# A change to a kernel

A Trainium2 kernel in Tile for eight cores. Each change is traced through the code before it is run; then its result is given, and at the end why.

## The inputs

From the reference program:

~~~python
kernel_name = 'mk_recurrent_d1_jaxref_r8_0b3c7f'
~~~

The reference program's inputs, by name, type and shape, before any split over the cores:

~~~text
L0_attn_hidden_states: bfloat16 [2, 1024, 512]
L0_attn_Wq: bfloat16 [4096, 512]
L0_attn_Wk: bfloat16 [1024, 512]
L0_attn_Wv: bfloat16 [1024, 512]
L0_attn_Wo: bfloat16 [512, 4096]
L0_attn_Wg: bfloat16 [4096, 512]
L0_attn_Win: bfloat16 [32, 512]
L0_attn_dt_bias: bfloat16 [32]
L0_attn_A_log_bias: bfloat16 [32]
L0_attn_gnorm_w: bfloat16 [128]
L0_ffn_gate: bfloat16 [8, 16]
L0_ffn_kernel: bfloat16 [512, 512]
L0_ffn_bias: bfloat16 [512]
L0_ffn_lora_A: bfloat16 [16, 32, 512]
L0_ffn_lora_B: bfloat16 [16, 512, 32]
L0_ffn_lora_A_shared: bfloat16 [32, 512]
L0_ffn_lora_B_shared: bfloat16 [512, 32]
~~~

## The kernel

This version passes the check below.

~~~python
import numpy as np
import ml_dtypes
from concourse import bass, mybir
BF = mybir.dt.bfloat16
F32 = mybir.dt.float32
F16 = mybir.dt.float16
ACT = mybir.ActivationFunctionType
ALU = mybir.AluOpType
ALL = ("core_a", "core_b", "hbm")
GROUPS = [list(range(8))]
def input_shard_spec():
    return {
        "L0_attn_Wq": (ALL, None),
        "L0_attn_Wk": (ALL, None),
        "L0_attn_Wv": (ALL, None),
        "L0_attn_Wg": (ALL, None),
        "L0_attn_Win": (ALL, None),
        "L0_attn_Wo": (None, ALL),
        "L0_attn_dt_bias": (ALL,),
        "L0_attn_A_log_bias": (ALL,),
        "L0_ffn_kernel": (None, ALL),
        "L0_ffn_bias": (ALL,),
        "L0_ffn_lora_B": (None, ALL, None),
        "L0_ffn_lora_B_shared": (ALL, None),
    }
def bf(a):
    return np.asarray(a, np.float32).astype(ml_dtypes.bfloat16)
def rope_tables():
    inv = 1.0 / 10000.0 ** (np.arange(0, 128, 2, dtype=np.float32) / 128)
    ang = np.arange(1024, dtype=np.float32)[:, None] * inv
    cos = np.concatenate([np.cos(ang)] * 2, -1).T
    sin = np.concatenate([-np.sin(ang), np.sin(ang)], -1).T
    return np.ascontiguousarray(cos), np.ascontiguousarray(sin)
def kernel(tc, ins, outs):
    from contextlib import ExitStack
    with ExitStack() as es:
        build(tc, {k: v for k, v in ins.items()}, outs[0], es)
PIECES = [(0, 4), (4, 4), (8, 4), (12, 2), (14, 1), (15, 1)]
def build(tc, ins, out, es):
    nc = tc.nc
    V, A, P, T, S = nc.vector, nc.scalar, nc.gpsimd, nc.tensor, nc.sync
    g = {k[3:]: v for k, v in ins.items()}
    x = g["attn_hidden_states"]
    pid = nc.sync.partition_id()
    ii = np.arange(128)
    cos_np, sin_np = rope_tables()
    c_id = nc.inline_tensor(bf(np.eye(128)), "c_id")
    c_tri = nc.inline_tensor((ii[:, None] <= ii[None, :]).astype(np.float32), "c_tri")
    c_trs = nc.inline_tensor((ii[:, None] > ii[None, :]).astype(np.float32), "c_trs")
    c_neg = nc.inline_tensor(bf(np.where(ii[:, None] > ii[None, :], -1e30, 0.0)), "c_neg")
    c_cos = nc.inline_tensor(cos_np, "c_cos")
    c_sin = nc.inline_tensor(sin_np, "c_sin")
    rr0 = np.zeros((128, 4, 128), np.float32)
    ll0 = np.zeros((128, 2, 128), np.float32)
    ll0[0:3] = 1.0
    for r in range(3, 23):
        rr0[r, (r - 3) % 4] = 1.0
    for r in range(1, 64):
        ll0[22 + r, 0, r] = 1.0
        ll0[22 + r, 1, 64 + r] = 1.0
        for half in range(2):
            rr0[22 + r, :, 64 * half : 64 * half + r] = -1e30
    ll0[86, 0, 64:] = 1.0
    rr0[86, :, 0:64] = -1e30
    c_rr = nc.inline_tensor(bf(rr0.reshape(128, 512)), "c_rr")
    c_ll = nc.inline_tensor(bf(ll0.reshape(128, 256)), "c_ll")
    sel = np.zeros((16, 4, 128), np.float32)
    for kt in range(4):
        for p in range(128):
            sel[4 * kt + p // 32, kt, p] = 1.0
    c_sel = nc.inline_tensor(bf(sel.reshape(16, 512)), "c_sel")
    dl = (ii[:, None] % 32 == np.arange(32)[None, :]).astype(np.float32)
    c_dl = nc.inline_tensor(bf(dl), "c_dl")
    const = es.enter_context(tc.tile_pool(name="const", bufs=1))
    work = es.enter_context(tc.tile_pool(name="work", bufs=2))
    ps = es.enter_context(tc.tile_pool(name="ps", bufs=1, space=bass.MemoryType.PSUM))
    dram = es.enter_context(tc.tile_pool(name="dram", bufs=1, space=bass.MemoryType.DRAM))
    def ct(shape, dt, name, tag=None, bufs=1):
        return const.tile(shape, dt, name=name, tag=tag or name, bufs=bufs)
    def wt(shape, dt, name, bufs=2):
        return work.tile(shape, dt, name=name, tag=name, bufs=bufs)
    def pt(tag, shape=(128, 512), dt=F32):
        if tag == "pa":
            rot[0] += 1
            tag = f"pa{rot[0] % 4}"
        return ps.tile(list(shape), dt, name=tag, tag=tag, bufs=1)
    rot = [0]
    def load(eng, name, src, shape, dt=BF, tag=None, bufs=1):
        t = ct(shape, dt, name, tag, bufs)
        eng.dma_start(out=t[:], in_=src)
        return t
    ET = mybir.EngineType
    es.enter_context(tc.manual_schedule(engines={ET.PE, ET.Activation, ET.DVE, ET.Pool, ET.SP}))
    xt = ct([128, 2, 512], BF, "xt")
    for b in range(2):
        S.dma_start(out=xt[:, b, :], in_=x[b, bass.ds(pid * 128, 128), :])
    ident = load(A, "ident", c_id[:, :], [128, 128])
    win_n = load(A, "win_n", g["attn_Win"][:, :], [4, 512])
    al_b = load(A, "al_b", g["attn_A_log_bias"][None, :].broadcast_to((128, 4)), [128, 4])
    wk_n = load(A, "wk_n", g["attn_Wk"][:, :], [128, 512])
    dtb_b = load(A, "dtb_b", g["attn_dt_bias"][None, :].broadcast_to((128, 4)), [128, 4])
    wq_n = load(S, "wq_n", g["attn_Wq"].rearrange("(h p) k -> p h k", p=128), [128, 4, 512], tag="t4", bufs=4)
    cosT = ct([128, 1024], F32, "cosT")
    sinT = ct([128, 1024], F32, "sinT")
    S.dma_start(out=cosT[0:64, 0:512], in_=c_cos[0:64, 0:512])
    S.dma_start(out=sinT[0:64, 0:512], in_=c_sin[0:64, 0:512])
    llc = load(S, "llc", c_ll[:, :].rearrange("r (s j) -> r s j", s=2), [128, 2, 128])
    rrc = load(S, "rrc", c_rr[:, :].rearrange("r (h i) -> r h i", h=4), [128, 4, 128])
    tri = load(S, "tri", c_tri[:, :], [128, 128], F32)
    trs = load(S, "trs", c_trs[:, :], [128, 128], F32)
    neg = load(S, "neg", c_neg[:, :], [128, 128])
    wv_n = load(S, "wv_n", g["attn_Wv"][:, :], [128, 512])
    A.add_instruction(mybir.InstLoadActFuncSet(act_func_set_id=6, name=nc.get_next_instruction_name(), engine=ET.Activation))
    mhalf = ct([128, 4], F32, "mhalf")
    V.memset(mhalf[:], -0.5)
    ones_f = ct([128, 128], F32, "ones_f")
    V.memset(ones_f[:], 1.0)
    ones_b = ct([128, 1], BF, "ones_b")
    V.memset(ones_b[:], 1.0)
    LL = ct([128, 2, 16, 128], BF, "LL")
    RR = ct([128, 2, 4, 8, 128], BF, "RR")
    idh = ct([128, 128], F16, "idh")
    V.tensor_copy(out=idh[:], in_=ident[:])
    wqT = ct([128, 4, 512], BF, "wqT")
    wgT = ct([128, 4, 512], BF, "wgT")
    wkT = ct([128, 4, 128], BF, "wkT")
    wvT = ct([128, 4, 128], BF, "wvT")
    wiT = ct([128, 4, 4], BF, "wiT")
    woT = ct([128, 4, 512], BF, "woT")
    def tr_small(dst, src_w, cp=A.copy):
        tp = pt("pa", (128, 512), BF)
        for k in range(4):
            T.transpose(out=tp[:, k * 128 : (k + 1) * 128], in_=src_w[:, k * 128 : (k + 1) * 128], identity=ident[:])
        cp(out=dst[:].rearrange("p k d -> p (k d)"), in_=tp[:])
    def tr_big(dst, src_w, k, eng, tag="pa"):
        tp = pt(tag, (128, 512), BF)
        for h in range(4):
            T.transpose(out=tp[:, h * 128 : (h + 1) * 128], in_=src_w[:, h, k * 128 : (k + 1) * 128], identity=ident[:])
        (A.copy if eng is A else V.tensor_copy)(out=dst[:, k, :], in_=tp[:])
    xna = [ct([128, 8, 4, 128], F16, f"xna{b}") for b in range(2)]
    mine = [ct([128, 4, 128], F16, f"mine{b}") for b in range(2)]
    st = ct([128, 2, 6], F32, "st")
    mv = ct([128, 2, 2], F32, "mv")
    rs = ct([128, 2], F32, "rs")
    xn = ct([128, 2, 512], F16, "xn")
    vr = ct([128, 2], F32, "vr")
    def var(b):
        V.bn_aggr(out=mv[:, b], in_=st[:, b])
        V.tensor_scalar(out=vr[:, b : b + 1], in0=mv[:, b, 1:2], scalar1=1e-5, scalar2=None, op0=ALU.add)
        P.tensor_tensor(out=rs[:, b : b + 1], in0=vr[:, b : b + 1], in1=mhalf[:, 0:1], op=ALU.pow)
    def norm(b):
        V.tensor_scalar(out=xn[:, b], in0=xt[:, b, :], scalar1=mv[:, b, 0:1], scalar2=rs[:, b : b + 1], op0=ALU.subtract, op1=ALU.mult)
        tp = pt("pa", (128, 512), F16)
        for k in range(4):
            T.transpose(out=tp[:, k * 128 : (k + 1) * 128], in_=xn[:, b, k * 128 : (k + 1) * 128], identity=idh[:])
        return tp
    def own(b, tp):
        V.tensor_copy(out=mine[b][:].rearrange("p k t -> p (k t)"), in_=tp[:])
    def spin(n):
        wp = pt("psY")
        for i in range(n):
            T.matmul(out=wp[:], lhsT=ident[:], rhs=wk_n[:], start=True, stop=True)
    with tc.collective(replica_groups=GROUPS, shared_outs=[t[:] for t in xna], sems=2) as cc:
        tp = pt("pa", (128, 4, 4), BF)
        for k in range(4):
            T.transpose(out=tp[:, k, :], in_=win_n[:, k * 128 : (k + 1) * 128], identity=ident[0:4, 0:4])
        A.copy(out=wiT[:], in_=tp[:])
        tr_small(wkT, wk_n)
        V.bn_stats(out=st[:, 0], in_=xt[:, 0, :])
        var(0)
        V.bn_stats(out=st[:, 1], in_=xt[:, 1, :])
        spin(4)
        tp0 = norm(0)
        var(1)
        own(0, tp0)
        expA = ct([128, 4], F32, "expA")
        A.activation(out=expA[:], in_=al_b[:], func=ACT.Exp)
        tr_big(wqT, wq_n, 0, A)
        own(1, norm(1))
        for b in range(2):
            inc = cc.remote_dma_broadcast_einops(xna[b][:], mine[b][:], remote_sem=cc.sems[b], repeat="R p k t -> S p R k t")
            cc.wait_inc(cc.sems[b], inc, acquire=[xna[b][:]])
    P.tensor_copy(out=cosT[64:128, 0:512], in_=cosT[0:64, 0:512])
    P.tensor_scalar(out=sinT[64:128, 0:512], in0=sinT[0:64, 0:512], scalar1=-1.0, scalar2=None, op0=ALU.mult)
    wg_n = ct([128, 4, 512], BF, "wg_n", tag="t4", bufs=4)
    V.tensor_copy(out=wg_n[0:1, 0, 0:1], in_=mine[1][0:1, 0, 0:1])
    S.dma_start(out=wg_n[:], in_=g["attn_Wg"].rearrange("(h p) k -> p h k", p=128))
    gate_t = load(S, "gate_t", g["ffn_gate"].rearrange("s n -> n s"), [16, 8])
    selc = load(S, "selc", c_sel[:, :], [16, 512])
    dlt = load(S, "dlt", c_dl[:, :], [128, 32])
    la = load(S, "la", g["ffn_lora_A"].rearrange("n r i -> (n r) i").rearrange("(t p) i -> p t i", p=128), [128, 4, 512], tag="t4", bufs=4)
    gnw = load(S, "gnw", g["attn_gnorm_w"][:, None], [128, 1])
    wo_n = load(S, "wo_n", g["attn_Wo"].rearrange("(t p) k -> p t k", p=128), [128, 4, 512], tag="t4", bufs=4)
    lb = load(S, "lb", g["ffn_lora_B"].rearrange("n o r -> o n r"), [64, 16, 32])
    las = load(S, "las", g["ffn_lora_A_shared"][:, :], [32, 512])
    lbs = load(S, "lbs", g["ffn_lora_B_shared"][:, :], [64, 32])
    kern = load(S, "kern", g["ffn_kernel"].rearrange("(t p) o -> p t o", p=128), [128, 4, 64])
    fb_b = load(S, "fb_b", g["ffn_bias"][None, :].broadcast_to((128, 64)), [128, 64])
    idf = ct([128, 128], F32, "idf")
    V.tensor_copy(out=idf[:], in_=ident[:])
    for k in range(1, 4):
        tr_big(wqT, wq_n, k, V if k == 2 else A)
    spin(5)
    for b in range(2):
        V.tensor_copy(out=RR[:, b], in_=rrc[:].unsqueeze(2).broadcast_to((128, 4, 8, 128)))
    A.copy(out=LL[:, 0], in_=llc[:, 0, :].unsqueeze(1).broadcast_to((128, 16, 128)))
    P.tensor_copy(out=LL[:, 1], in_=llc[:, 1, :].unsqueeze(1).broadcast_to((128, 16, 128)))
    kT = ct([128, 2, 1024], F16, "kT")
    ktm = ct([128, 2, 8, 128], BF, "ktm")
    vtm = ct([128, 2, 8, 128], BF, "vtm")
    fsl = ct([128, 2, 8, 64], F32, "fsl")
    qT, sg = {}, {}
    def proj(wT, n0, Q):
        b, q = divmod(Q, 2)
        pp = pt("pa")
        for k in range(4):
            T.matmul(out=pp[:], lhsT=wT[:, k, n0 : n0 + 128], rhs=xna[b][:, 4 * q : 4 * q + 4, k, :], start=k == 0, stop=k == 3)
        return pp
    def rope(pp, cos, sin, dst):
        shape = list(pp.shape)
        held = {}
        def post(between=lambda: None, mid=lambda: None, eng=P):
            sw = wt([128, 512], F32, "sw", 3)
            flat = pp.rearrange("p n t -> p (n t)")
            A.copy(out=sw[0:64, :], in_=flat[64:128])
            between()
            A.copy(out=sw[64:128, :], in_=flat[0:64])
            mid()
            m1 = wt([128, 512], F32, "m1", 3)
            swv = sw[:].rearrange("p (n t) -> p n t", n=shape[1])
            m1v = m1[:].rearrange("p (n t) -> p n t", n=shape[1])
            V.tensor_tensor(out=m1v, in0=pp, in1=cos.unsqueeze(1).broadcast_to(shape), op=ALU.mult)
            eng.tensor_tensor(out=swv, in0=swv, in1=sin.unsqueeze(1).broadcast_to(shape), op=ALU.mult)
            held["x"] = (m1v, swv)
        def add(eng=V, t0=0, t1=shape[2]):
            m1v, swv = held["x"]
            eng.tensor_tensor(out=dst[:, :, t0:t1], in0=m1v[:, :, t0:t1], in1=swv[:, :, t0:t1], op=ALU.add)
        return post, add
    def do_v(Q):
        b, q = divmod(Q, 2)
        vp = pt("pa", (128, 4, 128))
        for j in range(4):
            for k in range(4):
                T.matmul(out=vp[:, j, :], lhsT=xna[b][:, 4 * q + j, k, :], rhs=wvT[:, k, :], start=k == 0, stop=k == 3)
        return (lambda: A.copy(out=vtm[:, b, 4 * q : 4 * q + 4, :], in_=vp[:])), None
    def do_k(Q):
        b, q = divmod(Q, 2)
        ts = slice(512 * q, 512 * q + 512)
        pp = proj(wkT, 0, Q)
        return rope(pp[:].unsqueeze(1), cosT[:, ts], sinT[:, ts], kT[:, b, ts].unsqueeze(1))
    def do_kt(Q):
        b, q = divmod(Q, 2)
        tp = pt("pa", (128, 512), F16)
        for j in range(4):
            c = 4 * q + j
            T.transpose(out=tp[:, j * 128 : (j + 1) * 128], in_=kT[:, b, c * 128 : (c + 1) * 128], identity=idh[:])
        return (lambda: A.copy(out=ktm[:, b, 4 * q : 4 * q + 4, :].rearrange("p c d -> p (c d)"), in_=tp[:])), None
    def proj_heads(wT, u):
        b, c = divmod(u, 8)
        pp = pt("pa", (128, 4, 128))
        for h in range(4):
            for k in range(4):
                T.matmul(out=pp[:, h, :], lhsT=wT[:, k, 128 * h : 128 * h + 128], rhs=xna[b][:, c, k, :], start=k == 0, stop=k == 3)
        return pp
    def do_q(u):
        c = u % 8
        qT[u] = ct([128, 4, 128], F16, f"qT{u}", tag="qT", bufs=4)
        ts = slice(128 * c, 128 * c + 128)
        return rope(proj_heads(wqT, u)[:], cosT[:, ts], sinT[:, ts], qT[u][:])
    def do_g(u):
        sg[u] = ct([128, 4, 128], BF, f"sg{u}", tag="sg", bufs=3)
        pp = proj_heads(wgT, u)
        def post():
            th = wt([128, 4, 128], BF, "th")
            A.activation(out=th[:], in_=pp[:], func=ACT.Tanh, scale=0.5)
            V.scalar_tensor_tensor(out=sg[u][:], in0=th[:], scalar=1.0, in1=pp[:], op0=ALU.add, op1=ALU.mult)
        return post, None
    def do_ffn(Q):
        b, q = divmod(Q, 2)
        fp = pt("pa", (128, 4, 64))
        for j in range(4):
            c = 4 * q + j
            for k in range(4):
                T.matmul(out=fp[:, j, :], lhsT=xna[b][:, c, k, :], rhs=weff[:, 4 * b + c // 2, k, :], start=k == 0, stop=k == 3)
        def post():
            fpre = wt([128, 4, 64], F32, "fpre", 1)
            V.tensor_tensor(out=fpre[:], in0=fp[:], in1=fb_b[:].unsqueeze(1).broadcast_to((128, 4, 64)), op=ALU.add)
            held["x"] = fpre
        def add():
            fpre = held["x"]
            fth = wt([128, 4, 64], F32, "fth", 1)
            A.activation(out=fth[:], in_=fpre[:], func=ACT.Tanh, scale=0.5)
            V.scalar_tensor_tensor(out=fsl[:, b, 4 * q : 4 * q + 4, :], in0=fth[:], scalar=1.0, in1=fpre[:], op0=ALU.add, op1=ALU.mult)
        held = {}
        return post, add
    state, Sm, qe, D, yps, ysqs, z1s, z2s, rstds, vws, parts, reds, fulls = ({} for _ in range(13))
    dt = ct([128, 2, 4, 8], F32, "dt")
    lnd = ct([128, 2, 4, 8], F32, "lnd")
    gg = ct([128, 2, 4, 8], F32, "gg")
    z = ct([128, 2, 4, 8], F32, "z")
    az = ct([128, 2, 4, 8], F32, "az")
    ggf = gg[:].rearrange("p b h c -> p b (h c)")
    rows = [ct([32, 9, 128], BF, f"rows{b}", tag="rows") for b in range(2)]
    dr = dram.tile([9, 64, 128], BF, name="dr", tag="dr")
    egb = [ct([128, 4, 1024], BF, f"egb{b}") for b in range(2)]
    wj = ct([128, 2, 4, 8], F32, "wj")
    dec = ct([128, 2, 4, 8], F32, "dec")
    def do_dt(b):
        dtp = pt("psS", (128, 8, 4))
        for c in range(8):
            for k in range(4):
                T.matmul(out=dtp[:, c, :], lhsT=xna[b][:, c, k, :], rhs=wiT[:, k, :], start=k == 0, stop=k == 3)
        V.tensor_tensor(out=z[:, b], in0=dtp[:].rearrange("p c h -> p h c"), in1=dtb_b[:].unsqueeze(2).broadcast_to((128, 4, 8)), op=ALU.add)
    def chain0(b):
        V.scalar_tensor_tensor(out=az[:, b], in0=z[:, b], scalar=-1.0, in1=z[:, b], op0=ALU.mult, op1=ALU.max)
        A.activation(out=az[:, b], in_=az[:, b], func=ACT.Exp, scale=-1.0)
    def chain1a(b):
        A.activation(out=az[:, b], in_=az[:, b], func=ACT.Ln, bias=1.0)
        V.scalar_tensor_tensor(out=dt[:, b], in0=z[:, b], scalar=0.0, in1=az[:, b], op0=ALU.max, op1=ALU.add)
        V.tensor_scalar(out=lnd[:, b], in0=dt[:, b], scalar1=1e-37, scalar2=None, op0=ALU.max)
        V.scalar_tensor_tensor(out=gg[:, b], in0=dt[:, b], scalar=-1.0, in1=expA[:].unsqueeze(2).broadcast_to((128, 4, 8)), op0=ALU.mult, op1=ALU.mult)
    def chain1b(b):
        A.activation(out=lnd[:, b], in_=lnd[:, b], func=ACT.Ln)
    gps, sdp = {}, {}
    def chain2a(b, tag):
        gp = gps[b] = pt(tag, (32, 2, 128))
        T.matmul(out=gp[:, 0, :], lhsT=ggf[:, b], rhs=tri[:], start=True, stop=True)
        T.matmul(out=gp[:, 1, :], lhsT=lnd[:, b].rearrange("p h c -> p (h c)"), rhs=idf[:], start=True, stop=True)
    def chain2b(b):
        gp, rw = gps[b], rows[b]
        r1 = wt([32, 2, 128], F32, "r1", 1)
        V.tensor_copy(out=rw[:, 0:7:6, :], in_=gp[:])
        V.tensor_tensor(out=r1[:], in0=gp[:], in1=rw[:, 0:7:6, :], op=ALU.subtract)
        V.tensor_copy(out=rw[:, 1:8:6, :], in_=r1[:])
        V.tensor_tensor(out=rw[:, 2, :], in0=r1[:, 0, :], in1=rw[:, 1, :], op=ALU.subtract)
        V.tensor_scalar(out=rw[:, 3:6, :], in0=rw[:, 0:3, :], scalar1=-1.0, scalar2=None, op0=ALU.mult)
        S.dma_start(out=dr[0:8, 32 * b : 32 * b + 32].rearrange("s r i -> r s i"), in_=rw[:, 0:8, :])
    def chain2c(b):
        A.activation(out=rows[b][:, 8, :], in_=gps[b][:, 0, :], func=ACT.Exp)
        S.dma_start(out=dr[8, 32 * b : 32 * b + 32], in_=rows[b][:, 8, :])
    def load_rows(b):
        rb = slice(32 * b, 32 * b + 32)
        S.dma_start(out=RR[0:3, b].rearrange("s h c i -> s (h c i)"), in_=dr[0:3, rb].rearrange("s r i -> s (r i)"))
        for half in range(2):
            S.dma_start(
                out=LL[3:23, half, 8 * b : 8 * b + 8].rearrange("r c i -> r (c i)"),
                in_=dr[3:8, rb].rearrange("s (h c) i -> s h (c i)", h=4),
            )
    def load_egb(Q):
        b, q = divmod(Q, 2)
        S.dma_start(
            out=egb[b][:, :, 512 * q : 512 * q + 512],
            in_=dr[8, 32 * b : 32 * b + 32].rearrange("(h c) i -> h (c i)", h=4)[:, 512 * q : 512 * q + 512].unsqueeze(0).broadcast_to((128, 4, 512)),
        )
    def chain3a(b, tag):
        sp = sdp[b] = pt(tag, (128, 3, 32))
        T.matmul(out=sp[:, 0, :], lhsT=trs[:], rhs=ggf[:, b], start=True, stop=True)
        T.matmul(out=sp[:, 1, :], lhsT=ones_f[:], rhs=ggf[:, b], start=True, stop=True)
    def chain3b(b):
        sp = sdp[b]
        A.activation(out=wj[:, b].rearrange("p h c -> p (h c)"), in_=sp[:, 0, :], func=ACT.Exp)
        A.activation(out=dec[:, b].rearrange("p h c -> p (h c)"), in_=sp[:, 1, :], func=ACT.Exp)
        V.tensor_tensor(out=wj[:, b], in0=wj[:, b], in1=dt[:, b], op=ALU.mult)
    def first_d():
        sp = sdp[0]
        T.matmul(out=sp[:, 2, :], lhsT=tri[:], rhs=ggf[:, 0], start=True, stop=True)
        dp = pt("psD", (128, 4, 128))
        for h in range(4):
            T.matmul(out=dp[:, h, :], lhsT=gg[:, 0, h, 0:1].broadcast_to((128, 128)), rhs=tri[:], start=True, stop=False)
            T.matmul(out=dp[:, h, :], lhsT=ident[:], rhs=neg[:], start=False, stop=True)
        bias = ct([128, 4], F32, "bias")
        V.tensor_tensor(out=bias[:], in0=lnd[:, 0, :, 0], in1=sp[:, 2, 0:32:8], op=ALU.subtract)
        def post():
            D[0] = wt([128, 4, 128], BF, "D")
            for h in range(4):
                A.activation(out=D[0][:, h, :], in_=dp[:, h, :], func=ACT.Exp, bias=bias[:, h : h + 1])
        return post
    gnf = ct([128, 1], F32, "gnf")
    def do_woT(h):
        tp = pt("pa", (128, 512), BF)
        for o in range(4):
            T.transpose(out=tp[:, o * 128 : (o + 1) * 128], in_=wo_n[:, o, h * 128 : (h + 1) * 128], identity=ident[:])
        if h % 2:
            V.tensor_scalar(out=woT[:, h, :], in0=tp[:], scalar1=gnf[:], scalar2=None, op0=ALU.mult)
        else:
            A.activation(out=woT[:, h, :], in_=tp[:], func=ACT.Copy, scale=gnf[:])
    gts = ct([128, 4, 8], BF, "gts")
    gm = ct([128, 4, 8, 32], BF, "gm")
    lbT = ct([128, 4, 64], BF, "lbT")
    lbsT = ct([32, 64], BF, "lbsT")
    ae = ct([128, 2, 512], BF, "ae")
    be = ct([128, 2, 64], BF, "be")
    base = ct([128, 4, 64], F32, "base")
    weff = ct([128, 8, 4, 64], BF, "weff")
    def ffn1(step):
        if step == 0:
            gtp = pt("psY", (128, 4, 8))
            for k in range(4):
                T.matmul(out=gtp[:, k, :], lhsT=selc[:, k * 128 : (k + 1) * 128], rhs=gate_t[:], start=True, stop=True)
            V.tensor_copy(out=gts[:], in_=gtp[:])
            return
        for k in range(2 * step - 2, 2 * step):
            P.tensor_tensor(
                out=gm[:, k], in0=gts[:, k, :].unsqueeze(2).broadcast_to((128, 8, 32)),
                in1=dlt[:].unsqueeze(1).broadcast_to((128, 8, 32)), op=ALU.mult,
            )
    def ffn1b():
        tp = pt("pa", (128, 4, 64), BF)
        for k in range(4):
            T.transpose(out=tp[:, k, :], in_=lb[:].rearrange("o n r -> o (n r)")[:, k * 128 : (k + 1) * 128], identity=ident[0:64, 0:64])
        A.copy(out=lbT[:], in_=tp[:])
        tp = pt("pa", (32, 64), BF)
        T.transpose(out=tp[:], in_=lbs[:], identity=ident[0:64, 0:64])
        A.copy(out=lbsT[:], in_=tp[:])
    def ffn2(m):
        if m < 2:
            pp = pt("pa")
            for k in range(4):
                T.matmul(out=pp[:], lhsT=gm[:, k, 4 * m : 4 * m + 4, :].rearrange("p s r -> p (s r)"), rhs=la[:, k, :], start=k == 0, stop=k == 3)
            A.copy(out=ae[:, m, :], in_=pp[:])
            pp = pt("pa", (128, 64))
            for k in range(4):
                T.matmul(out=pp[:], lhsT=gm[:, k, 4 * m : 4 * m + 4, :].rearrange("p s r -> p (s r)"), rhs=lbT[:, k, :], start=k == 0, stop=k == 3)
            V.tensor_copy(out=be[:, m, :], in_=pp[:])
            return
        pp = pt("pa", (128, 4, 64))
        for k in range(4):
            T.matmul(out=pp[:, k, :], lhsT=las[:, k * 128 : (k + 1) * 128], rhs=lbsT[:], start=True, stop=True)
        V.tensor_tensor(out=base[:], in0=pp[:], in1=kern[:], op=ALU.add)
    def ffn3(s):
        pp = pt("pa", (128, 4, 64))
        r0 = 32 * (s % 4)
        for k in range(4):
            T.matmul(
                out=pp[:, k, :], lhsT=ae[r0 : r0 + 32, s // 4, k * 128 : (k + 1) * 128],
                rhs=be[r0 : r0 + 32, s // 4, :], start=True, stop=True, tile_position=(r0, 0),
            )
        V.tensor_tensor(out=weff[:, s], in0=pp[:], in1=base[:], op=ALU.add)
    def place(u):
        b, c = divmod(u, 8)
        Q, j = divmod(u, 4)
        return b, c, Q, slice(c * 128, (c + 1) * 128), slice(j * 128, (j + 1) * 128)
    def do_d(u):
        b, c, Q, cs, js = place(u)
        dp = pt("psD")
        for half in range(2):
            T.matmul(
                out=dp[:].rearrange("p (s h i) -> p s h i", s=2, h=4)[:, half], lhsT=LL[:, half, u, :],
                rhs=RR[:, b, :, c, 64 * half : 64 * half + 64], start=True, stop=True,
            )
        dps[u] = dp
    dps, sps = {}, {}
    def do_dexp(u):
        dp = dps[u]
        D[u] = wt([128, 4, 128], BF, "D")
        A.activation(
            out=D[u][:].rearrange("p h (s i) -> p s h i", s=2), in_=dp[:].rearrange("p (s h i) -> p s h i", s=2, h=4), func=ACT.Exp
        )
    def do_s(u):
        b, c, Q, cs, js = place(u)
        sp_ = pt("psS")
        T.matmul(out=sp_[:], lhsT=kT[:, b, cs], rhs=qT[u][:], start=True, stop=True)
        sps[u] = sp_
    def do_sm(u):
        sp_ = sps[u]
        Sm[u] = wt([128, 4, 128], BF, "Sm")
        V.tensor_tensor(out=Sm[u][:].rearrange("p h i -> p (h i)"), in0=sp_[:], in1=D[u][:].rearrange("p h i -> p (h i)"), op=ALU.mult)
    def do_qe(u):
        b, c, Q, cs, js = place(u)
        if c > 0:
            qe[u] = wt([128, 4, 128], BF, "qe")
            V.tensor_tensor(out=qe[u][:], in0=qT[u][:], in1=egb[b][:, :, cs], op=ALU.mult)
    def do_y(u):
        b, c, Q, cs, js = place(u)
        yp = yps[u] = pt("psY", (128, 4, 128))
        for h in range(4):
            T.matmul(out=yp[:, h, :], lhsT=vtm[:, b, c, :], rhs=Sm[u][:, h, :], start=True, stop=c == 0)
            if c > 0:
                T.matmul(out=yp[:, h, :], lhsT=state[b, c][:, h, :], rhs=qe[u][:, h, :], start=False, stop=True)
        ysqs[u] = wt([128, 4, 128], BF, "ysq")
        A.activation(out=ysqs[u][:], in_=yp[:], func=ACT.Square)
    def do_z1(u):
        b, c, Q, cs, js = place(u)
        yp = yps[u]
        z1s[u] = wt([128, 4, 128], BF, "z1")
        V.tensor_tensor(out=z1s[u][:], in0=yp[:], in1=sg[u][:], op=ALU.mult)
    def do_vw(u):
        b, c, Q, cs, js = place(u)
        if c < 7:
            vws[u] = wt([128, 4, 128], BF, "vw")
            if u == 0:
                P.tensor_tensor(
                    out=vws[u][:], in0=vtm[:, b, c, :].unsqueeze(1).broadcast_to((128, 4, 128)),
                    in1=wj[:, b, :, c].unsqueeze(2).broadcast_to((128, 4, 128)), op=ALU.mult,
                )
                return
            for h in range(4):
                A.activation(out=vws[u][:, h, :], in_=vtm[:, b, c, :], func=ACT.Copy, scale=wj[:, b, h, c : c + 1])
    sds = {}
    def do_sd(u):
        b, c, Q, cs, js = place(u)
        if 0 < c < 7:
            sds[u] = wt([128, 4, 128], F32, "sd", 2)
            P.tensor_tensor(out=sds[u][:], in0=state[b, c][:], in1=dec[:, b, :, c].unsqueeze(2).broadcast_to((128, 4, 128)), op=ALU.mult)
    cps = {}
    def do_cs(u):
        b, c, Q, cs, js = place(u)
        if c == 7:
            return
        cps[u] = pt("pc", (128, 4, 128))
        T.matmul(out=cps[u][:].rearrange("p h e -> p (h e)"), lhsT=ktm[:, b, c, :], rhs=vws[u][:].rearrange("p h e -> p (h e)"), start=True, stop=True)
    def do_state(u):
        b, c, Q, cs, js = place(u)
        if c == 7:
            return
        new = state[b, c + 1] = wt([128, 4, 128], BF, "state")
        if u == 0:
            V.tensor_copy(out=new[:], in_=cps[u][:])
        elif c == 0:
            A.copy(out=new[:], in_=cps[u][:])
        else:
            V.tensor_tensor(out=new[:], in0=cps[u][:], in1=sds[u][:], op=ALU.add)
    def do_ssq(u):
        ssp = pt("psS", (128, 4))
        for h in range(4):
            T.matmul(out=ssp[:, h : h + 1], lhsT=ysqs[u][:, h, :], rhs=ones_b[:], start=True, stop=True)
        ms = wt([128, 4], F32, "ms")
        V.tensor_scalar(out=ms[:], in0=ssp[:], scalar1=1.0 / 128, scalar2=1e-5, op0=ALU.mult, op1=ALU.add)
        rstds[u] = wt([128, 4], BF, "rstd")
        P.tensor_tensor(out=rstds[u][:], in0=ms[:], in1=mhalf[:], op=ALU.pow)
    def do_rb(u):
        rb = pt("pa", (128, 4, 128))
        for h in range(4):
            T.matmul(out=rb[:, h, :], lhsT=rstds[u][:, h : h + 1].broadcast_to((128, 128)), rhs=ident[:], start=True, stop=True)
        z2s[u] = wt([128, 4, 128], BF, "z2")
        V.tensor_tensor(out=z2s[u][:], in0=rb[:], in1=z1s[u][:], op=ALU.mult)
    def do_wo(u):
        op_ = pt("pa")
        for h in range(4):
            T.matmul(out=op_[:], lhsT=z2s[u][:, h, :], rhs=woT[:, h, :], start=h == 0, stop=h == 3)
        for i, (u0, n) in enumerate(PIECES):
            if u0 <= u < u0 + n:
                if u == u0:
                    parts[i] = ct([128, n, 512], BF, f"part{i}", tag="t4" if n == 4 else f"part{i}", bufs=4 if n == 4 else 1)
                A.copy(out=parts[i][:, u - u0, :], in_=op_[:])
    def open_cc(i, gathers):
        u0, n = PIECES[i]
        reds[i] = wt([128, n, 64], BF, "red", 3)
        for p in gathers:
            big = PIECES[p][1] == 4
            fulls[p] = ct([128, 8, PIECES[p][1], 64], BF, f"full{p}", tag="full" if big else f"full{p}", bufs=2 if big else 1)
        cm = tc.collective(
            replica_groups=GROUPS, shared_outs=[reds[i][:]] + [fulls[p][:] for p in gathers],
            shared_ins=[parts[i][:]], sems=1 + len(gathers),
        )
        cc = cm.__enter__()
        inc = cc.remote_dma_broadcast_einops(
            reds[i][:], parts[i][:], remote_sem=cc.sems[0], reduce="R p u (S f) -> S p u f", op=ALU.add,
        )
        cc.wait_inc(cc.sems[0], inc, acquire=[reds[i][:]], acquire_for_writing=[parts[i][:]])
        return cm, cc
    def do_fin(i):
        u0, n = PIECES[i]
        b, c = divmod(u0, 8)
        t1 = wt([128, n, 64], F32, "t1", 1)
        V.scalar_tensor_tensor(out=t1[:], in0=reds[i][:], scalar=0.5, in1=fsl[:, b, c : c + n, :], op0=ALU.mult, op1=ALU.mult)
        fins[i] = wt([128, n, 64], BF, "fin", 2)
        V.tensor_tensor(out=fins[i][:], in0=t1[:], in1=xres[b][:, c : c + n, :], op=ALU.add)
    def do_ag(cc, i, sem):
        do_fin(i)
        inc = cc.remote_dma_broadcast_einops(fulls[i][:], fins[i][:], remote_sem=cc.sems[sem], repeat="R p u f -> S p R u f")
        cc.wait_inc(cc.sems[sem], inc, acquire=[fulls[i][:]])
    def close_cc(cm):
        cm.__exit__(None, None, None)
    fins = {}
    def do_out(i):
        u0, n = PIECES[i]
        b, c = divmod(u0, 8)
        for u in range(n):
            S.dma_start(
                out=out[b, (c + u) * 128 : (c + u + 1) * 128, :].rearrange("p (r f) -> p r f", r=8),
                in_=fulls[i][:, :, u, :],
            )
    last = {u0 + n - 1: i for i, (u0, n) in enumerate(PIECES)}
    def nothing():
        pass
    def slot_a(u):
        return do_q(u + 2) if u + 2 < 16 else (nothing, None)
    def slot_b(u):
        return do_g(u + 1) if u + 1 < 16 else (nothing, None)
    def slot_c(u):
        Q, j = divmod(u, 4)
        if Q < 3 and j:
            return (do_k, do_v, do_kt)[j - 1](Q + 1)
        if u in (4, 8, 12):
            return do_ffn(Q - 1)
        if u == 13:
            return do_ffn(3)
        return nothing, None
    def extra(u):
        if u == 1:
            do_woT(2)
            do_woT(3)
        if u == 2:
            ffn1b()
        if u == 3:
            ffn2(0)
            ffn2(2)
            ffn3(0)
            ffn3(1)
        if u == 4:
            chain2a(1, "pa")
            chain2b(1)
            chain2c(1)
            load_rows(1)
            load_egb(2)
            load_egb(3)
        if u == 5:
            ffn3(2)
        if u == 6:
            chain3a(1, "pa")
            chain3b(1)
            ffn3(3)
        if u == 7:
            ffn2(1)
        if u in (9, 10):
            ffn3({9: 4, 10: 5}[u])
        if u == 11:
            ffn3(6)
            ffn3(7)
    late = []
    do_dt(0)
    chain0(0)
    kpost, kadd = do_k(0)
    chain1a(0)
    tr_small(wvT, wv_n, V.tensor_copy)
    kpost(lambda: chain1b(0))
    q0post, q0add = do_q(0)
    chain2a(0, "pa")
    chain3a(0, "pc")
    chain2b(0)
    d0post = first_d()
    q0post(eng=V)
    kadd(V, 0, 128)
    kadd(P, 128, 512)
    q0add()
    chain2c(0)
    load_rows(0)
    d0post()
    vpost, _ = do_v(0)
    do_s(0)
    ktpost, _ = do_kt(0)
    chain3b(0)
    ffn1(0)
    q1post, q1add = do_q(1)
    do_sm(0)
    vpost()
    ktpost()
    do_vw(0)
    do_dt(1)
    def mid1():
        chain0(1)
        tr_big(wgT, wg_n, 0, V)
        chain1a(1)
        tr_big(wgT, wg_n, 1, V)
        tr_big(wgT, wg_n, 2, A)
        tr_big(wgT, wg_n, 3, V, "psD")
        chain1b(1)
    q1post(mid=mid1)
    ffn1(1)
    q1add(P)
    ffn1(2)
    V.tensor_scalar(out=gnf[:], in0=gnw[:], scalar1=0.5, scalar2=None, op0=ALU.mult)
    def rest():
        load_egb(0)
        load_egb(1)
        S.dma_start(out=cosT[:, 512:1024], in_=c_cos[:, 512:1024])
        S.dma_start(out=sinT[:, 512:1024], in_=c_sin[:, 512:1024])
        for b in range(2):
            S.dma_start(out=xres[b][:], in_=x[b].rearrange("(c p) k -> p c k", p=128)[:, :, bass.ds(pid * 64, 64)])
    xres = [ct([128, 8, 64], BF, f"xres{b}") for b in range(2)]
    for u in range(16):
        Q, j = divmod(u, 4)
        more = u < 15
        do_y(u)
        do_cs(u)
        if u == 0:
            rest()
            gpost, _ = do_g(0)
            do_state(u)
            gpost()
        if u == 0:
            do_ssq(u)
            do_d(u + 1)
            do_dexp(u + 1)
            post_a, add_a = slot_a(u)
            do_s(u + 1)
            do_sd(u + 1)
            do_vw(u + 1)
            do_qe(u + 1)
            do_sm(u + 1)
            do_z1(u)
            post_a()
            add_a(P)
        else:
            post_a, add_a = slot_a(u)
            do_state(u)
            do_ssq(u)
            do_z1(u)
            for add in late:
                add()
            late = []
            if more:
                do_d(u + 1)
            post_a()
            if more:
                do_sd(u + 1)
                do_dexp(u + 1)
                do_qe(u + 1)
            post_b, add_b = slot_c(u)
            early_wo = j in (0, 3)
            if early_wo and u > 2:
                do_wo(u - 1)
            if more:
                do_s(u + 1)
                do_sm(u + 1)
            post_b()
            if more:
                do_vw(u + 1)
            if add_a:
                add_a(P)
            extra(u)
            if u == 2:
                do_wo(0)
            if not early_wo and u > 1:
                do_wo(u - 1)
        post_c, add_c = slot_b(u)
        do_rb(u)
        post_c()
        late = [a for a in (add_b, add_c) if a] if u else []
        if u == 0:
            do_woT(0)
            do_woT(1)
        if u - 1 in last and last[u - 1] < 3:
            cm, cc = open_cc(last[u - 1], [last[u - 1]])
        if u - 2 in last and last[u - 2] < 3:
            i = last[u - 2]
            do_ag(cc, i, 1)
            close_cc(cm)
            do_out(i)
        if u == 14:
            cm, cc = open_cc(3, [])
            close_cc(cm)
    cm, cc = open_cc(4, [3])
    do_wo(15)
    do_ag(cc, 3, 1)
    close_cc(cm)
    do_out(3)
    cm, cc = open_cc(5, [4, 5])
    do_ag(cc, 4, 1)
    do_out(4)
    do_ag(cc, 5, 2)
    close_cc(cm)
    do_out(5)
~~~

## The check

Each version is built for the chip and then run in the instruction-level simulator with its race detector on. The run must end, and the outputs must be finite and agree with the reference within bounds. A version can fail by a data race, a semaphore race, a deadlock, NaN or inf, wrong values, a read of memory that it has not written, or a refusal by the build. The simulator fills memory that was never written with NaN and refuses most reads of bytes that still belong to an earlier tile. Tile gives a tile its slot at its first write; tiles of one tag take their slots in the order in which the code first writes them, while other ready work may be reordered; a deadlock over slots is found when the kernel is built. The race detector takes semaphore waits and drains, with what follows from them, as order. Queue order serves between TensorE's matmuls and transposes, except in the row-tile case below; on another engine it does not order a compute instruction's write after an earlier compute instruction's read, whatever the distance. It also counts as data races, when nothing orders them, two engines on one PSUM bank and 32-partition quadrant, reads included; two matmuls from different row tiles of one tiling mode into one bank and quadrant; and two Pool instructions in which different Q7 cores both read or both write the same 16 partitions, the cores being counted from each operand's start partition. A wait on an engine's compute instruction covers its earlier compute instructions. Most reads of SBUF or PSUM bytes last written under another tensor's name are refused, padding included.

## Change 1, to the kernel above

~~~diff
--- before.py
+++ after.py
@@ -521,7 +521,7 @@
         else:
             V.tensor_tensor(out=new[:], in0=cps[u][:], in1=sds[u][:], op=ALU.add)
     def do_ssq(u):
-        ssp = pt("psS", (128, 4))
+        ssp = pt("psS" if u < 13 else "pa", (128, 4))
         for h in range(4):
             T.matmul(out=ssp[:, h : h + 1], lhsT=ysqs[u][:, h, :], rhs=ones_b[:], start=True, stop=True)
         ms = wt([128, 4], F32, "ms")
@@ -592,10 +592,8 @@
         Q, j = divmod(u, 4)
         if Q < 3 and j:
             return (do_k, do_v, do_kt)[j - 1](Q + 1)
-        if u in (4, 8, 12):
-            return do_ffn(Q - 1)
-        if u == 13:
-            return do_ffn(3)
+        if u in (4, 8, 13, 14):
+            return do_ffn({4: 0, 8: 1, 13: 2, 14: 3}[u])
         return nothing, None
     def extra(u):
         if u == 1:
@@ -606,8 +604,6 @@
         if u == 3:
             ffn2(0)
             ffn2(2)
-            ffn3(0)
-            ffn3(1)
         if u == 4:
             chain2a(1, "pa")
             chain2b(1)
@@ -625,9 +621,8 @@
             ffn2(1)
         if u in (9, 10):
             ffn3({9: 4, 10: 5}[u])
-        if u == 11:
-            ffn3(6)
-            ffn3(7)
+        if u in (11, 12):
+            ffn3(u - 5)
     late = []
     do_dt(0)
     chain0(0)
@@ -704,12 +699,16 @@
             add_a(P)
         else:
             post_a, add_a = slot_a(u)
-            do_state(u)
-            do_ssq(u)
+            if u > 12:
+                do_ssq(u)
+                do_state(u)
+            else:
+                do_state(u)
+                do_ssq(u)
+            if u == 4:
+                ffn3(0)
+                ffn3(1)
             do_z1(u)
-            for add in late:
-                add()
-            late = []
             if more:
                 do_d(u + 1)
             post_a()
@@ -729,6 +728,13 @@
                 do_vw(u + 1)
             if add_a:
                 add_a(P)
+            for add in late:
+                add()
+            if u - 3 in last and last[u - 3] < 3:
+                i = last[u - 3]
+                do_ag(cc, i, 1)
+                close_cc(cm)
+                do_out(i)
             extra(u)
             if u == 2:
                 do_wo(0)
@@ -743,11 +749,6 @@
             do_woT(1)
         if u - 1 in last and last[u - 1] < 3:
             cm, cc = open_cc(last[u - 1], [last[u - 1]])
-        if u - 2 in last and last[u - 2] < 3:
-            i = last[u - 2]
-            do_ag(cc, i, 1)
-            close_cc(cm)
-            do_out(i)
         if u == 14:
             cm, cc = open_cc(3, [])
             close_cc(cm)
~~~

### Trace

1. The hunks, in order.
- `do_ssq`: the PSUM tag becomes "psS" for u < 13 and "pa" (rotating pa0..pa3) for u ≥ 13.
- `slot_c`: `do_ffn` runs at u = 4, 8, 13, 14 for quarters 0, 1, 2, 3. It touches pa, `fpre`, `fth` (bufs 1 each), `fsl` and `weff`.
- `extra(3)`: loses `ffn3(0)` and `ffn3(1)`.
- `extra(11)`, `extra(12)`: now do `ffn3(6)` and `ffn3(7)`.
- Loop head: for u > 12 `do_ssq` precedes `do_state`; at u = 4 `ffn3(0)` and `ffn3(1)` are added; the `late` adds leave this place.
- Loop middle: the `late` adds come after `add_a(P)`, and the `do_ag`/`close_cc`/`do_out` group moves here under `u - 3 in last`.
- Loop tail: the old `u - 2` group is removed.

2. `do_ssq` in pa, u = 13. The pa first writes are `do_q(15)`, `ssp`, `do_ffn(2)`, `do_wo(12)`, `do_g(14)`, `do_rb(13)`. The fifth reuses the slot of `do_q(15)`, whose readers are in `post_a()`, called long before. The sixth reuses the slot of `ssp`, read by the V `tensor_scalar` inside `do_ssq`. Each old tile's readers come earlier in code than the new tile's writer. At u = 14 there is no `do_q`: `ssp`, `do_ffn(3)`, `do_wo(13)`, `do_g(15)`, `do_rb(14)`; again the readers lie within four allocations. At u = 15 `ssp`, `do_wo(14)` and `do_rb(15)` are used, with nothing left open. The operands stay a [128, 4] fp32 PSUM output and a V read, both legal.

3. Does `do_ffn` meet written `weff`? Quarter 0 reads `weff[:, 4 * b + c // 2]` for s = 0, 1, now written at u = 4 before `slot_c(4)`; `base`, `ae[:, 0]` and `be[:, 0]` come from `extra(3)`. Quarter 1 (u = 8) reads s = 2, 3, written in `extra(5)` and `extra(6)`. Quarter 2 (u = 13) reads s = 4, 5 from `extra(9)` and `extra(10)`. Quarter 3 (u = 14) reads s = 6, 7 from u = 11, 12. `ffn2(1)` at u = 7 precedes all of s ≥ 4. Every read has a writer under its own name.

4. The pa order at u = 4: `do_q(6)` first, then `ffn3(0)`, `ffn3(1)`, then `post_a()` reads `do_q(6)`, then `do_ffn(0)`, then `do_wo(3)` takes the slot of `do_q(6)`. Its readers were issued before. This closes.

5. Is the removal of `late = []` a double call? The tail still has `late = [a for a in (add_b, add_c) if a] if u else []` in each trip, so each list runs once, in the next trip. The list of u = 14 runs in u = 15.

6. Late rope adds. `do_k` at u = 1 holds m1/sw (bufs 3) until the add in u = 2, now after `post_a()` of `do_q(4)`. The m1 sequence is q3, k, q4, q5, q6. q6 (u = 4) reuses k's slot, and k was added in u = 2. `do_kt` at u = 3 reads `kT` written in u = 2. No cycle.

7. Late ffn adds. `fpre = wt([128, 4, 64], F32, "fpre", 1)` has a single slot, first written by V in `post()`. Its readers are in `add()`: the ACT Tanh and V's `scalar_tensor_tensor` with `in1=fpre[:]`.
- u = 4 and u = 8: one post each, the adds run in u = 5 and u = 9, with no other `fpre` between. These are fine.
- u = 13: `post_b()` writes fpre#1 (quarter 2). Its `add` enters `late` at the tail of u = 13.
- u = 14: `slot_c(14)` returns `do_ffn(3)`. The code order is `post_b()`, `do_vw(15)`, no `add_a`, then `for add in late: add()`.
So V is given the write of fpre#2 before V's read of fpre#1. Does anything release fpre#1 earlier? Its remaining readers are exactly the two instructions in the late add.

8. Could the scheduler move the ready add ahead of the blocked post? The context opens `tc.manual_schedule(engines={ET.PE, ET.Activation, ET.DVE, ET.Pool, ET.SP})`, naming all five engines. Its body is not printed, but the name and the hand interleaving indicate that each queue keeps code order. On that reading the `tensor_tensor` into fpre#2 waits for the slot of fpre#1; the slot is freed only after `scalar_tensor_tensor` of quarter 2, which is behind it on VectorE. The Trainium skill's PSUM page states that the VectorE queue is strict FIFO, so the later read cannot pass. This is a cycle of one engine with itself.

9. Does the older order have this clash? In the old version quarters 2 and 3 were at u = 12 and 13, also adjacent, but the `late` loop stood before `post_a()` and `post_b()`. At u = 13 the add of quarter 2 therefore preceded the post of quarter 3. Both moves are needed to make the cycle: adjacent quarters, and the adds after `post_b()`.

10. The moved `do_ag`: `last` has keys 3, 7, 11 for pieces 0..2, so it runs at u = 6, 10, 14. `open_cc` runs at the tails of u = 4, 8, 12, so `cm` and `cc` are open. `fsl` for piece 2 is written by the late add at u = 14 just before `do_fin(2)`. Piece 3 opens at the tail of u = 14, after the close, and `do_wo(13)` precedes it. Piece 3's `fsl` comes from the late add of u = 15, before `do_ag(cc, 3, 1)`. `full2` reuses the slot of `full0`, whose `do_out(0)` is in u = 6. No fault here.

11. The swap of `do_ssq` and `do_state` at u > 12 only reorders independent V work. `pc` is freed by `do_state(u)` before `do_cs(u + 1)`.

12. Weighing: data order, `weff`, pa rotation and collective order all hold. The single-slot tag `fpre` at u = 14 has its second write ahead of the first tile's last V reader on the same in-order engine. This is certain on any schedule that keeps code order, and it would be found when the kernel is built. The only doubt is whether the schedule could lift the ready add over the blocked write. The forecast is a deadlock over the `fpre` slot.

Verdict before the run: it deadlocks (chance of passing: 5 in 100).

### Result

The version deadlocked.

~~~text
concourse.bass_interp.DeadlockException: Deadlock detected!
Tile fpre_2399 (needed by I-2400, InstTensorTensor from kernel.py::287) is waiting for a slot of tag 'fpre' (without tag= or offset=, a tile's tag is its name) of pool 'work' (bufs=1); all of that tag's slots are held by fpre_2302.
Tile pa2_2464 (needed by I-2465, InstMatmult from kernel.py::526) is waiting for a slot of tag 'pa2' (without tag= or offset=, a tile's tag is its name) of pool 'ps' (bufs=1); all of that tag's slots are held by pa2_2378.
If the tiles on a line above must be live at the same time, raise bufs= for their tag or give some of them another tag.
Core 0, ins I-2403, InstTensorScalarPtr from kernel.py::293 deadlocked waiting for instruction I-2400, InstTensorTensor from kernel.py::287 to start in instruction I-2403
Core 0, ins I-2405, InstTensorScalarPtr from kernel.py::566 deadlocked waiting for instruction I-2403, InstTensorScalarPtr from kernel.py::293 to complete in instruction I-2405
Core 0, ins I-2407, InstTensorTensor from kernel.py::568 deadlocked waiting for instruction I-2405, InstTensorScalarPtr from kernel.py::566 to complete in instruction I-2407
Core 0, ins I-2408, InstRemoteDMABroadcastHostgenTriggerAnt from kernel.py::571 deadlocked waiting for instruction I-2407, InstTensorTensor from kernel.py::568 to complete in instruction I-2408
Core 0, ins I-2409, InstRemoteWaitInc from kernel.py::572 deadlocked waiting for instruction I-2408, InstRemoteDMABroadcastHostgenTriggerAnt from kernel.py::571 to complete in instruction I-2409
Core 0, ins I-2410, InstDMACopy from kernel.py::580 deadlocked waiting for instruction I-2409, InstRemoteWaitInc from kernel.py::572 to complete in instruction I-2410
Core 0, ins I-2410, InstDMACopy from kernel.py::580 deadlocked waiting for instruction I-2408, InstRemoteDMABroadcastHostgenTriggerAnt from kernel.py::571 to complete in instruction I-2410
[cut]
~~~

## Trying a fix

Steps 7 and 8 found it: `fpre_2399`, written by I-2400, awaits `fpre_2302`, whose reader I-2403 queues behind. `pa2_2464`, u = 15's `ssp`, likely only awaits I-2400's read of `pa2_2378`. The message is cut. The repair must put quarter 2's add before `post_b()` at u = 14.

~~~diff
--- before.py
+++ after.py
@@ -724,4 +724,8 @@
                 do_s(u + 1)
                 do_sm(u + 1)
+            if u == 14:
+                for add in late:
+                    add()
+                late = []
             post_b()
             if more:
~~~

At u = 14 both readers of quarter 2's `fpre` now precede the next write, and `fsl` is still ready before `do_fin(2)`. Emptying `late` prevents a second call; quarter 3 still adds in u = 15, after quarter 2 has released `fth`. The pa slot follows once VectorE moves. No buffer is added, so space is unchanged. The remaining risk is a fault of the moved collective that the deadlock hid. Chance of passing: 88 in 100.

The patched version passed the check.

The pass confirms that reading quarter 2 before quarter 3 is written ends the deadlock; the hidden fault feared for the moved collective did not show, though the patched version was not run on a chip. The patch cures the fault and moves the add forward only at u = 14, where it still stands after `do_sm(15)`, later than in the original kernel. The try's "The repair must put quarter 2's add before `post_b()`" is too strong: a second `fpre` buffer would also break this cycle (not run). No other printed place needs mending.

## Why change 1 failed

The rule comes from the message and the code: under `manual_schedule` VectorE keeps code order, so when a `bufs=1` tag's old tile is read on VectorE and its next tile is first written there, the read must come first in the code. In the original kernel the `late` loop stood before `post_a()` and `post_b()`, so adjacent quarters at u = 12 and 13 were safe.

On a chip. The build stops while the instructions are being ordered, so no program exists and nothing reaches a chip.

The trace in hindsight. Step 7 decided it, with step 8 closing the cycle. Step 9 is false in "Both moves are needed to make the cycle: adjacent quarters, and the adds after `post_b()`". Quarters 2 and 3 were already adjacent at u = 12 and 13, as that step itself says. Moving the adds behind `post_b()` is enough; with the old positions of `do_ffn` the same cycle would fall at u = 13 (not run). Step 8 rested on the unprinted body of `manual_schedule`; the message settles that doubt and the one left in step 12, since the late read waits for the blocked write to start. The pa2 wait does not upset step 2: the ssp of u = 15 comes five allocations after that of u = 14 and meets the `do_ffn(3)` slot, whose reader is the stuck write.

To carry over. When a deferred consumer is moved later in a hand-scheduled kernel, check for each tag it reads that no read of the old tile is queued behind the write that takes its slot, on the same engine, or waits for something that is. With a single slot that write is the next tile's first one, so two producers in adjacent trips are the place to look.
